# A change to a kernel

A Trainium2 kernel in Tile for eight cores. Each change is traced through the code before it is run; then its result is given, and at the end why.

## The reference

~~~python
import numpy as np
import jax
import jax.numpy as jnp
def _softmax(x, axis=-1):
    return jax.nn.softmax(x, axis=axis)
def _gelu(x):
    return jax.nn.gelu(x, approximate=True)
def _silu(x):
    return jax.nn.silu(x)
def _sigmoid(x):
    return jax.nn.sigmoid(x)
def _layernorm(x, axis=-1, eps=1e-5):
    m = jnp.mean(x, axis=axis, keepdims=True)
    v = jnp.var(x, axis=axis, keepdims=True)
    return (x - m) / jnp.sqrt(v + eps)
def _scatter_add(tgt, idx, src, axis=0):
    return tgt.at[idx].add(src)
def _segment_sum(src, seg, n):
    return jax.ops.segment_sum(src, seg, n)
kernel_name = 'mk_adj_resnorm_d2_adj_128_c4e846'
def setup_float32(seed: int = 0):
    np.random.seed(seed)
    _w = jnp.asarray
    def _rec_inputs():
        import jax
        import jax.numpy as jnp
        _gk = jax.random.key(0)
        x = -0.0003929 + 0.9999 * jax.random.normal(jax.random.fold_in(_gk, 1), (16, 1024, 128), jnp.float32)
        _a = jax.random.bernoulli(jax.random.fold_in(_gk, 2), 0.015625, (1024, 1024))
        _a = jnp.logical_or(_a, jnp.swapaxes(_a, -1, -2))
        _a = jnp.logical_or(_a, jnp.eye(1024, dtype=bool))
        _af = _a.astype(jnp.float32)
        _af = _af * jax.random.uniform(jax.random.fold_in(_gk, 3), (1024, 1024), jnp.float32, 0.05, 0.00012207)
        adj = _af
        return x, adj
    x, adj = _rec_inputs()
    def _L0_gnn_setup():
        import jax, jax.numpy as jnp
        import numpy as np
        key = jax.random.key(0)
        k1, k2, k3, k4 = jax.random.split(key, 4)
        B, N, F_in, F_out = (16, 8192, 128, 128)
        x = jax.random.normal(k1, (B, N, F_in), dtype=jnp.float32)
        adj = jax.random.uniform(k2, (N, N), dtype=jnp.float32) / N
        stdv = 1.0 / np.sqrt(F_in)
        weight = jax.random.uniform(k3, (F_in, F_out), dtype=jnp.float32, minval=-stdv, maxval=stdv)
        bias = jax.random.uniform(k4, (F_out,), dtype=jnp.float32, minval=-stdv, maxval=stdv)
        return {'x': x, 'adj': adj, 'weight': weight, 'bias': bias}
    _L0_gnn_all = _L0_gnn_setup()
    _L0_gnn_in = {k: v for k, v in _L0_gnn_all.items() if k in ('weight', 'bias', )}
    del _L0_gnn_all
    def _L1_gnn_setup():
        import jax, jax.numpy as jnp
        import numpy as np
        B, N, D = (32, 1024, 128)
        TIME_STEP = 5
        key = jax.random.key(0)
        ks = jax.random.split(key, 12)
        s2 = 1.0 / np.sqrt(2 * D)
        s1 = 1.0 / np.sqrt(D)
        return {'input': jax.random.normal(ks[0], (B, N, D), jnp.float32), 'in_matrix': jax.random.uniform(ks[1], (N, N), jnp.float32), 'out_matrix': jax.random.uniform(ks[2], (N, N), jnp.float32), 'w3_w': jax.random.normal(ks[3], (D, 2 * D), jnp.float32) * s2, 'w3_b': jnp.zeros((D,), jnp.float32), 'u3_w': jax.random.normal(ks[4], (D, D), jnp.float32) * s1, 'u3_b': jnp.zeros((D,), jnp.float32), 'w4_w': jax.random.normal(ks[5], (D, 2 * D), jnp.float32) * s2, 'w4_b': jnp.zeros((D,), jnp.float32), 'w5_w': jax.random.normal(ks[6], (D, 2 * D), jnp.float32) * s2, 'w5_b': jnp.zeros((D,), jnp.float32), 'u5_w': jax.random.normal(ks[7], (D, D), jnp.float32) * s1, 'u5_b': jnp.zeros((D,), jnp.float32), 'time_step': TIME_STEP}
    _L1_gnn_all = _L1_gnn_setup()
    _L1_gnn_in = {k: v for k, v in _L1_gnn_all.items() if k in ('w3_w', 'w3_b', 'u3_w', 'u3_b', 'w4_w', 'w4_b', 'w5_w', 'w5_b', 'u5_w', 'u5_b', )}
    del _L1_gnn_all
    return {
        "x": x,
        "adj": adj,
        "L0_gnn_weight": _L0_gnn_in["weight"],
        "L0_gnn_bias": _L0_gnn_in["bias"],
        "L1_gnn_w3_w": _L1_gnn_in["w3_w"],
        "L1_gnn_w3_b": _L1_gnn_in["w3_b"],
        "L1_gnn_u3_w": _L1_gnn_in["u3_w"],
        "L1_gnn_u3_b": _L1_gnn_in["u3_b"],
        "L1_gnn_w4_w": _L1_gnn_in["w4_w"],
        "L1_gnn_w4_b": _L1_gnn_in["w4_b"],
        "L1_gnn_w5_w": _L1_gnn_in["w5_w"],
        "L1_gnn_w5_b": _L1_gnn_in["w5_b"],
        "L1_gnn_u5_w": _L1_gnn_in["u5_w"],
        "L1_gnn_u5_b": _L1_gnn_in["u5_b"],
    }
def reference_float32(x, adj, L0_gnn_weight, L0_gnn_bias, L1_gnn_w3_w, L1_gnn_w3_b, L1_gnn_u3_w, L1_gnn_u3_b, L1_gnn_w4_w, L1_gnn_w4_b, L1_gnn_w5_w, L1_gnn_w5_b, L1_gnn_u5_w, L1_gnn_u5_b):
    import jax
    import jax.numpy as jnp
    def _L0_gnn_ref(x, adj, weight, bias):
        import jax, jax.numpy as jnp
        import numpy as np
        support = jnp.einsum('bnf,fo->bno', x, weight)
        output = jnp.einsum('nm,bmo->bno', adj, support)
        return output + bias
    def _L1_gnn_ref(input, in_matrix, out_matrix, w3_w, w3_b, u3_w, u3_b, w4_w, w4_b, w5_w, w5_b, u5_w, u5_b, time_step):
        import jax, jax.numpy as jnp
        import numpy as np
        B, N, D = (32, 1024, 128)
        TIME_STEP = 5
        def step(h, _):
            m_in = jnp.einsum('nm,bmd->bnd', in_matrix, h)
            m_out = jnp.einsum('nm,bmd->bnd', out_matrix, h)
            av = jnp.concatenate([m_in, m_out], axis=-1)
            u3 = h @ u3_w.T + u3_b
            z = jax.nn.sigmoid(av @ w3_w.T + w3_b + u3)
            r = jax.nn.sigmoid(av @ w4_w.T + w4_b + u3)
            hv = jnp.tanh(av @ w5_w.T + w5_b + (r * h @ u5_w.T + u5_b))
            h = (1.0 - z) * h + z * hv
            return (h, None)
        h, _ = jax.lax.scan(step, input, None, length=time_step)
        return h
    x = _layernorm(x + _L0_gnn_ref(x, adj, L0_gnn_weight, L0_gnn_bias), axis=-1)
    x = _layernorm(x + _L1_gnn_ref(x, adj, adj, L1_gnn_w3_w, L1_gnn_w3_b, L1_gnn_u3_w, L1_gnn_u3_b, L1_gnn_w4_w, L1_gnn_w4_b, L1_gnn_w5_w, L1_gnn_w5_b, L1_gnn_u5_w, L1_gnn_u5_b, 5), axis=-1)
    return x
def setup_inputs():
    return {k: jnp.asarray(v).astype(jnp.bfloat16) for k, v in setup_float32(0).items()}
def reference(**inputs):
    out = reference_float32(**{k: v.astype(jnp.float32) for k, v in inputs.items()})
    return jax.tree.map(lambda v: v.astype(jnp.bfloat16), out)
~~~

## The kernel

This version passes the check below.

~~~python
import concourse.bass as bass
from concourse import mybir
from concourse.kernels.custom_comms.operand import get_peer_info
from concourse.libnrt import PhysicalAddress, logical_to_physical_core_id
from concourse.masks import make_identity
BF16 = mybir.dt.bfloat16
F32 = mybir.dt.float32
ACTF = mybir.ActivationFunctionType
ALU = mybir.AluOpType
ET = mybir.EngineType
N = 1024
D = 128
KB = 8
STEPS = 5
EPS = 1e-5
def rank_address(arm, rank):
    logical = arm.logical - arm.logical % 8 + rank
    return PhysicalAddress.from_phys(logical_to_physical_core_id(logical, arm.node_id_4), node_id=arm.node_id_4)
def input_shard_spec():
    return {"x": (("core_a", "core_b", "hbm"), None, None)}
def kernel(tc, ins, outs):
    nc = tc.nc
    out = outs[0]
    x = ins["x"]
    with (
        tc.sbuf_pool(name="const", bufs=1) as const,
        tc.sbuf_pool(name="work", bufs=2) as work,
        tc.sbuf_pool(name="state", bufs=1) as state,
        tc.psum_pool(name="pbig", bufs=3) as pbig,
        tc.psum_pool(name="prz", bufs=2) as prz,
        tc.psum_pool(name="phv", bufs=2) as phv,
        tc.psum_pool(name="ptr", bufs=1) as ptr,
    ):
        adjT = [const.tile([128, KB, 512], BF16, name=f"adjT{j}") for j in range(2)]
        xs = [const.tile([128, KB, D], BF16, name=f"x{b}") for b in range(2)]
        def load_adj(i):
            nc.sync.dma_start_transpose(out=adjT[i // 2][:, :, (i % 2) * 256 : (i % 2 + 1) * 256], in_=ins["adj"][i * 256 : (i + 1) * 256, :])
        w0 = const.tile([128, D], BF16, name="w0")
        brow = const.tile([1, D], BF16, name="brow")
        wsb = {}
        for k in ("w3_w", "w4_w", "w5_w", "u3_w", "u5_w"):
            wsb[k] = const.tile([128, 256 if k[0] == "w" else 128], BF16, name=k)
        load_adj(0)
        nc.sync.dma_start(out=xs[0][:], in_=x[0].rearrange("(k p) d -> p k d", p=128))
        load_adj(1)
        nc.scalar.dma_start(out=w0[:], in_=ins["L0_gnn_weight"][:, :])
        nc.scalar.dma_start(out=brow[:], in_=ins["L0_gnn_bias"].rearrange("(o d) -> o d", o=1))
        load_adj(2)
        nc.sync.dma_start(out=xs[1][:], in_=x[1].rearrange("(k p) d -> p k d", p=128))
        load_adj(3)
        for k in ("w3_w", "w4_w", "w5_w", "u3_w", "u5_w"):
            nc.sync.dma_start(out=wsb[k][:], in_=ins["L1_gnn_" + k][:, :])
        bcol = {}
        for k in ("w3_b", "w4_b", "w5_b", "u3_b", "u5_b"):
            t = const.tile([128, 1], BF16, name=k)
            nc.sync.dma_start(out=t[:], in_=ins["L1_gnn_" + k].rearrange("(p o) -> p o", o=1))
            bcol[k] = t
        ident = const.tile([128, 128], BF16, name="ident")
        make_identity(nc, ident[:])
        nident = const.tile([128, 128], BF16, name="nident")
        nc.vector.tensor_scalar(nident[:], ident[:], -1.0, None, op0=ALU.mult)
        ones = const.tile([1, 128], BF16, name="ones")
        nc.vector.memset(ones[:], 1.0)
        brow4 = const.tile([1, 4, D], BF16, name="brow4")
        for i in range(4):
            nc.vector.tensor_copy(brow4[:, i, :], brow[:])
        eps = const.tile([128, 1], F32, name="eps")
        nc.vector.memset(eps[:], EPS)
        neghalf = const.tile([128, 8], F32, name="neghalf")
        nc.vector.memset(neghalf[:], -0.5)
        center = const.tile([128, 128], BF16, name="center")
        nc.vector.tensor_scalar(center[:], ident[:], 1.0 / D, None, op0=ALU.subtract)
        bz = const.tile([128, 1], F32, name="bz")
        nc.gpsimd.tensor_add(bz[:], bcol["w3_b"][:], bcol["u3_b"][:])
        br = const.tile([128, 1], F32, name="br")
        nc.gpsimd.tensor_add(br[:], bcol["w4_b"][:], bcol["u3_b"][:])
        bh = const.tile([128, 1], F32, name="bh")
        nc.gpsimd.tensor_add(bh[:], bcol["w5_b"][:], bcol["u5_b"][:])
        wT = const.tile([128, 5, 128], BF16, name="wT")
        def prep_weights():
            pw = prz.tile([128, 512], F32, name="rz")
            pw2 = prz.tile([128, 512], F32, name="rz")
            def grp(dst, terms):
                for i, (ap, rhs) in enumerate(terms):
                    nc.tensor.matmul(dst, lhsT=ap, rhs=rhs[:], start=(i == 0), stop=(i == len(terms) - 1))
            w3, w4, w5 = wsb["w3_w"], wsb["w4_w"], wsb["w5_w"]
            grp(pw[:, 0:128], [(w4[:, 0:128], ident), (w4[:, 128:256], ident)])
            grp(pw[:, 128:256], [(w3[:, 0:128], ident), (w3[:, 128:256], ident), (w4[:, 0:128], nident), (w4[:, 128:256], nident)])
            grp(pw[:, 256:384], [(w5[:, 0:128], ident), (w5[:, 128:256], ident)])
            grp(pw2[:, 0:128], [(wsb["u3_w"][:], ident)])
            grp(pw2[:, 128:256], [(wsb["u5_w"][:], ident)])
            nc.scalar.activation(wT[:, 0:3, :], pw[:, 0:384].rearrange("p (a d) -> p a d", a=3), ACTF.Copy)
            nc.scalar.activation(wT[:, 3:5, :], pw2[:, 0:256].rearrange("p (a d) -> p a d", a=2), ACTF.Copy)
        W4T, WDT, W5T, U3T, U5T = [wT[:, i, :] for i in range(5)]
        hN0 = [state.tile([128, KB, D], BF16, name=f"hN0_{b}") for b in range(2)]
        hN = [[state.tile([128, KB, D], BF16, name=f"hN_{b}_{i}") for i in range(2)] for b in range(2)]
        hT0 = [[state.tile([128, 512], BF16, name=f"hT0_{b}_{j}") for j in range(2)] for b in range(2)]
        curN = [hN0[0], hN0[1]]
        curT = [[hT0[b][j] for j in range(2)] for b in range(2)]
        def mm_adj(ps, src, j, ks):
            for k in ks:
                nc.tensor.matmul(ps[:], lhsT=src[:, k, :], rhs=adjT[j][:, k, :], start=(k == 0), stop=(k == KB - 1))
        def centred_norm(ps, dst, n):
            st = work.tile([128, 2, 6], F32, name="st2")
            ag = work.tile([128, 4, 2], F32, name="ag2")
            rs = work.tile([128, 4], F32, name="rs2")
            sq = work.tile([128, 128], BF16, name="sq")
            h = n // 2
            for i in range(h):
                nc.scalar.activation(sq[:], ps[:, i, :], ACTF.Square, scale=D**-0.5, accum_out=ag[:, i, 1:2])
            for i in range(h, n):
                nc.vector.bn_stats(st[:, i - h, :], ps[:, i, :])
            for i in range(h, n):
                nc.vector.bn_aggr(ag[:, i, :], st[:, i - h, :])
            nc.gpsimd.tensor_scalar(rs[:, :n], ag[:, :n, 1], EPS, None, op0=ALU.add)
            nc.gpsimd.tensor_tensor(rs[:, :n], rs[:, :n], neghalf[:, :n], op=ALU.pow)
            for i in range(h):
                nc.scalar.activation(dst[:, i, :], ps[:, i, :], ACTF.Copy, scale=rs[:, i : i + 1])
            nc.vector.tensor_mul(dst[:, h:n, :], ps[:, h:n, :], rs[:, h:n].unsqueeze(2).broadcast_to([128, n - h, 128]))
        wz = const.tile([128, 512], BF16, name="wz")
        nc.vector.memset(wz[:], 0.0)
        def warm(n):
            pw = phv.tile([128, 512], F32, name="hv")
            for _ in range(n):
                nc.tensor.matmul(pw[:], lhsT=wz[:, :128], rhs=wz[:], start=True, stop=True)
        L = {}
        def s1(b, j, h):
            if h == 0:
                py = pbig.tile([128, 512], F32, name="big")
                L[b, j] = dict(py=py, yT=work.tile([128, 512], BF16, name="yT"))
            py, yT = L[b, j]["py"], L[b, j]["yT"]
            sl = slice(256 * h, 256 * h + 256)
            for k in range(KB):
                nc.tensor.matmul(py[:, sl], lhsT=xs[b][:, k, :], rhs=adjT[j][:, k, sl], start=(k == 0), stop=(k == KB - 1))
        def ycopy(b, j):
            py, yT = L[b, j]["py"], L[b, j]["yT"]
            for h in range(2):
                sl = slice(256 * h, 256 * h + 256)
                nc.scalar.activation(yT[:, sl], py[:, sl], ACTF.Copy)
        def s2a(b, j):
            ps = prz.tile([128, 4, 128], F32, name="rz") if b == 0 else phv.tile([128, 4, 128], F32, name="hv")
            L[b, j]["ps"] = ps
            nc.tensor.matmul(ps[:], lhsT=ident[:], rhs=xs[b][:, 4 * j : 4 * j + 4, :], start=True, stop=False)
        def s2b(b, j):
            ps, yT = L[b, j]["ps"], L[b, j]["yT"]
            for i in range(4):
                nc.tensor.matmul(ps[:, i, :], lhsT=yT[:, i * 128 : (i + 1) * 128], rhs=w0[:], start=False, stop=False, skip_group_check=True)
            nc.tensor.matmul(ps[:], lhsT=ones[:], rhs=brow4[:], start=False, stop=True)
        def stats(b, j):
            ps = L[b, j]["ps"]
            st = work.tile([128, 4, 6], F32, name="st")
            ag = work.tile([128, 4, 2], F32, name="ag")
            rs = work.tile([128, 4], F32, name="rs")
            for i in reversed(range(4)):
                nc.vector.bn_stats(st[:, i, :], ps[:, i, :])
            for i in reversed(range(4)):
                nc.vector.bn_aggr(ag[:, i, :], st[:, i, :])
            if (b, j) == (1, 1):
                nc.gpsimd.tensor_scalar(rs[:], ag[:, :, 1], EPS, None, op0=ALU.add)
                nc.gpsimd.tensor_tensor(rs[:], rs[:], neghalf[:, :4], op=ALU.pow)
            else:
                nc.scalar.activation(rs[:], ag[:, :, 1], ACTF.Sqrt, bias=eps[:])
            L[b, j].update(ag=ag, rs=rs)
        def norm(b, j):
            ps, ag, rs = L[b, j]["ps"], L[b, j]["ag"], L[b, j]["rs"]
            nb = work.tile([128, 4], F32, name="nb")
            if (b, j) != (1, 1):
                nc.vector.reciprocal(rs[:], rs[:])
            nc.vector.scalar_tensor_tensor(nb[:], ag[:, :, 0], -1.0, rs[:], op0=ALU.mult, op1=ALU.mult)
            for i in range(4):
                dst = hN0[b][:, 4 * j + i, :]
                if i < 2:
                    nc.scalar.activation(dst, ps[:, i, :], ACTF.Identity, bias=nb[:, i : i + 1], scale=rs[:, i : i + 1])
                else:
                    nc.vector.tensor_scalar(dst, ps[:, i, :], rs[:, i : i + 1], nb[:, i : i + 1], op0=ALU.mult, op1=ALU.add)
        def s3(b, j):
            pt = ptr.tile([128, 512], BF16, name="tr")
            for i in range(4):
                nc.tensor.transpose(pt[:, i * 128 : (i + 1) * 128], hN0[b][:, 4 * j + i, :], ident[:])
            nc.vector.tensor_copy(hT0[b][j][:], pt[:])
        mT = [[None, None], [None, None]]
        padj = [[None, None], [None, None]]
        def adj_part(b, j, half, ks=None):
            ks = ks or range(4 * half, 4 * half + 4)
            if ks[0] == 0:
                padj[b][j] = pbig.tile([128, 512], F32, name="big")
            mm_adj(padj[b][j], curN[b], j, ks)
            if ks[-1] == KB - 1:
                mT[b][j] = work.tile([128, 512], BF16, name=f"mT{j}")
                if j == 0:
                    nc.scalar.activation(mT[b][j][:], padj[b][j][:], ACTF.Copy)
                else:
                    nc.vector.tensor_copy(mT[b][j][:], padj[b][j][:])
        G = {}
        def g1(b, j, lo=0, w=512):
            prz_t = prz.tile([128, 512], F32, name="rz")
            sl = slice(lo, lo + w)
            nc.tensor.matmul(prz_t[:, :w], lhsT=U3T, rhs=curT[b][j][:, sl], start=True, stop=False)
            nc.tensor.matmul(prz_t[:, :w], lhsT=W4T, rhs=mT[b][j][:, sl], start=False, stop=True)
            r = work.tile([128, 512], BF16, name=f"r{j}")
            nc.scalar.activation(r[:, :w], prz_t[:, :w], ACTF.Sigmoid, bias=br[:])
            G[b, j, lo] = dict(rz=prz_t, r=r)
        def g2(b, j, lo=0, w=512):
            g = G[b, j, lo]
            sl = slice(lo, lo + w)
            nc.tensor.matmul(g["rz"][:, :w], lhsT=WDT, rhs=mT[b][j][:, sl], start=False, stop=True, skip_group_check=True)
            z = work.tile([128, 512], BF16, name=f"z{j}")
            rh = work.tile([128, 512], BF16, name=f"rh{j}")
            nc.vector.tensor_mul(rh[:, :w], g["r"][:, :w], curT[b][j][:, sl])
            nc.scalar.activation(z[:, :w], g["rz"][:, :w], ACTF.Sigmoid, bias=bz[:])
            hv = phv.tile([128, 512], F32, name="hv")
            nc.tensor.matmul(hv[:, :w], lhsT=W5T, rhs=mT[b][j][:, sl], start=True, stop=False)
            g.update(z=z, rh=rh, hv=hv)
        def g3(b, j, lo=0, w=512):
            g = G[b, j, lo]
            sl = slice(lo, lo + w)
            nc.tensor.matmul(g["hv"][:, :w], lhsT=U5T, rhs=g["rh"][:, :w], start=False, stop=True)
            hvs = work.tile([128, 512], BF16, name=f"hvs{j}")
            nc.scalar.activation(hvs[:, :w], g["hv"][:, :w], ACTF.Tanh, bias=bh[:])
            d = work.tile([128, 512], BF16, name=f"d{j}")
            nc.vector.tensor_sub(d[:, :w], hvs[:, :w], curT[b][j][:, sl])
            nc.vector.tensor_mul(d[:, :w], g["z"][:, :w], d[:, :w])
            hn = work.tile([128, 512], BF16, name=f"hT_{b}_{j}")
            nc.vector.tensor_add(hn[:, :w], curT[b][j][:, sl], d[:, :w])
            g["hn"] = hn
        def g4(b, j, t):
            g = G[b, j, 0]
            pt = ptr.tile([128, 4, 128], BF16, name="tr")
            for i in range(4):
                nc.tensor.transpose(pt[:, i, :], g["hn"][:, i * 128 : (i + 1) * 128], ident[:])
            nc.vector.tensor_copy(hN[b][t % 2][:, 4 * j : 4 * j + 4, :], pt[:])
            curT[b][j] = g["hn"]
        chunks = []
        def ln2(b, j, lo=0, w=512):
            hn = G[b, j, lo]["hn"]
            nb = w // 128
            ps = pbig.tile([128, 4, 128], F32, name="big")
            for i in range(nb):
                nc.tensor.matmul(ps[:, i, :], lhsT=hn[:, i:w:nb], rhs=center[:], start=True, stop=False)
                nc.tensor.matmul(ps[:, i, :], lhsT=hT0[b][j][:, lo + i : lo + w : nb], rhs=center[:], start=False, stop=True)
            fin = state.tile([128, nb, D], BF16, name=f"fin{b}_{j}_{lo}")
            centred_norm(ps, fin, nb)
            c = len(chunks)
            every = everys[c]
            chunks.append(c)
            rows = slice(512 * j + lo, 512 * j + lo + w)
            src = fin[:].rearrange("p k d -> p (k d)")
            for arm in tc.SwitchCoreId([ET.Pool, ET.SP]):
                r = arm.logical % 8
                root = rank_address(arm, 0)
                if r != 0:
                    to = get_peer_info(arm.pa, root)
                    tcc.remote_dma(every[:, r - 1, :], src, remote_sem=tcc.sems[c], pid=to.peer_pid, routing_id=to.peer_routing_id, dma_engine_mask=to.peer_dma_mask)
                else:
                    total = sum(get_peer_info(rank_address(arm, q), root).peer_dma_mask.bit_count() for q in range(1, 8))
                    nc.sync.dma_start(out=out[b, rows, :].rearrange("(p k) d -> p (k d)", p=128), in_=src)
                    tcc.wait_entry_barrier(synchronizes=[])
                    tcc.wait_inc(tcc.sems[c], total, acquire=[every[:]])
                    o = out.rearrange("(r b) n d -> b r n d", b=2)[b, 1:8, rows, :]
                    nc.sync.dma_start(out=o.rearrange("r (p k) d -> p r (k d)", p=128), in_=every[:])
        plan = [(0, 0, 0, 512), (0, 1, 0, 512), (1, 0, 0, 512), (1, 1, 0, 256), (1, 1, 256, 256)]
        everys = [state.tile([128, 7, p[3]], BF16, name=f"every{c}") for c, p in enumerate(plan)]
        with tc.collective(replica_groups=[list(range(8))], shared_outs=[e[:] for e in everys], sems=5) as tcc:
            with tc.manual_schedule(engines={ET.PE}):
                with tc.manual_schedule(engines={ET.Activation, ET.DVE}):
                    scr = const.tile([128, 1], F32, name="scr")
                    nc.scalar.activation(scr[:], eps[:], ACTF.Sqrt)
                    warm(11)
                    s1(0, 0, 0)
                    s1(0, 0, 1)
                    ycopy(0, 0)
                    s2a(0, 0)
                    s2b(0, 0)
                    stats(0, 0)
                    s1(0, 1, 0)
                    s1(1, 0, 0)
                    s1(1, 0, 1)
                    norm(0, 0)
                    ycopy(1, 0)
                    s2a(1, 0)
                    s1(0, 1, 1)
                    s2b(1, 0)
                    stats(1, 0)
                    ycopy(0, 1)
                    s2a(0, 1)
                    s3(0, 0)
                    s1(1, 1, 0)
                    s2b(0, 1)
                    s1(1, 1, 1)
                    norm(1, 0)
                    stats(0, 1)
                    ycopy(1, 1)
                    s2a(1, 1)
                    s3(1, 0)
                    adj_part(0, 0, 0)
                    s2b(1, 1)
                    norm(0, 1)
                    nc.scalar.activation(scr[:], eps[:], ACTF.Sigmoid)
                    stats(1, 1)
                    adj_part(0, 1, 0)
                    prep_weights()
                    s3(0, 1)
                    adj_part(0, 0, 1)
                    adj_part(0, 1, 1)
                    norm(1, 1)
                pend = None
                for ph in range(2 * STEPS - 2):
                    t, Y = ph // 2, ph % 2
                    X = 1 - Y
                    g1(Y, 0)
                    adj_part(X, 0, 0)
                    g2(Y, 0)
                    g1(Y, 1)
                    adj_part(X, 1, 0)
                    if pend:
                        g4(*pend)
                        curN[pend[0]] = hN[pend[0]][pend[2] % 2]
                    g3(Y, 0)
                    g2(Y, 1)
                    if ph == 0:
                        s3(1, 1)
                    adj_part(X, 0, 1)
                    g3(Y, 1)
                    adj_part(X, 1, 1, range(4, 6))
                    g4(Y, 0, t)
                    curN[Y] = hN[Y][t % 2]
                    adj_part(X, 1, 1, range(6, 8))
                    pend = (Y, 1, t)
            g1(0, 0)
            adj_part(1, 0, 0)
            g2(0, 0)
            g1(0, 1)
            g4(*pend)
            g3(0, 0)
            adj_part(1, 0, 1)
            g2(0, 1)
            adj_part(1, 1, 0)
            ln2(0, 0)
            g3(0, 1)
            g1(1, 0)
            adj_part(1, 1, 1)
            g2(1, 0)
            ln2(0, 1)
            g1(1, 1, 0, 256)
            g3(1, 0)
            g2(1, 1, 0, 256)
            g1(1, 1, 256, 256)
            g3(1, 1, 0, 256)
            g2(1, 1, 256, 256)
            ln2(1, 0)
            g3(1, 1, 256, 256)
            ln2(1, 1, 0, 256)
            ln2(1, 1, 256, 256)
~~~

## The check

Each version is built for the chip and then run in the instruction-level simulator with its race detector on. The run must end, and the outputs must be finite and agree with the reference within bounds. A version can fail by a data race, a semaphore race, a deadlock, NaN or inf, wrong values, a read of memory that it has not written, or a refusal by the build. The simulator fills memory that was never written with NaN and refuses most reads of bytes that still belong to an earlier tile. Tile gives a tile its slot at its first write; tiles of one tag take their slots in the order in which the code first writes them, while other ready work may be reordered; a deadlock over slots is found when the kernel is built. The race detector takes semaphore waits and drains, with what follows from them, as order. Queue order serves between TensorE's matmuls and transposes, except in the row-tile case below; on another engine it does not order a compute instruction's write after an earlier compute instruction's read, whatever the distance. It also counts as data races, when nothing orders them, two engines on one PSUM bank and 32-partition quadrant, reads included; two matmuls from different row tiles of one tiling mode into one bank and quadrant; and two Pool instructions in which different Q7 cores both read or both write the same 16 partitions, the cores being counted from each operand's start partition. A wait on an engine's compute instruction covers its earlier compute instructions. Most reads of SBUF or PSUM bytes last written under another tensor's name are refused, padding included.

## Change 1, to the kernel above

~~~diff
--- before.py
+++ after.py
@@ -100,23 +100,6 @@
         def mm_adj(ps, src, j, ks):
             for k in ks:
                 nc.tensor.matmul(ps[:], lhsT=src[:, k, :], rhs=adjT[j][:, k, :], start=(k == 0), stop=(k == KB - 1))
-        def centred_norm(ps, dst, n):
-            st = work.tile([128, 2, 6], F32, name="st2")
-            ag = work.tile([128, 4, 2], F32, name="ag2")
-            rs = work.tile([128, 4], F32, name="rs2")
-            sq = work.tile([128, 128], BF16, name="sq")
-            h = n // 2
-            for i in range(h):
-                nc.scalar.activation(sq[:], ps[:, i, :], ACTF.Square, scale=D**-0.5, accum_out=ag[:, i, 1:2])
-            for i in range(h, n):
-                nc.vector.bn_stats(st[:, i - h, :], ps[:, i, :])
-            for i in range(h, n):
-                nc.vector.bn_aggr(ag[:, i, :], st[:, i - h, :])
-            nc.gpsimd.tensor_scalar(rs[:, :n], ag[:, :n, 1], EPS, None, op0=ALU.add)
-            nc.gpsimd.tensor_tensor(rs[:, :n], rs[:, :n], neghalf[:, :n], op=ALU.pow)
-            for i in range(h):
-                nc.scalar.activation(dst[:, i, :], ps[:, i, :], ACTF.Copy, scale=rs[:, i : i + 1])
-            nc.vector.tensor_mul(dst[:, h:n, :], ps[:, h:n, :], rs[:, h:n].unsqueeze(2).broadcast_to([128, n - h, 128]))
         wz = const.tile([128, 512], BF16, name="wz")
         nc.vector.memset(wz[:], 0.0)
         def warm(n):
@@ -230,37 +213,169 @@
                 nc.tensor.transpose(pt[:, i, :], g["hn"][:, i * 128 : (i + 1) * 128], ident[:])
             nc.vector.tensor_copy(hN[b][t % 2][:, 4 * j : 4 * j + 4, :], pt[:])
             curT[b][j] = g["hn"]
-        chunks = []
-        def ln2(b, j, lo=0, w=512):
-            hn = G[b, j, lo]["hn"]
-            nb = w // 128
-            ps = pbig.tile([128, 4, 128], F32, name="big")
-            for i in range(nb):
-                nc.tensor.matmul(ps[:, i, :], lhsT=hn[:, i:w:nb], rhs=center[:], start=True, stop=False)
-                nc.tensor.matmul(ps[:, i, :], lhsT=hT0[b][j][:, lo + i : lo + w : nb], rhs=center[:], start=False, stop=True)
-            fin = state.tile([128, nb, D], BF16, name=f"fin{b}_{j}_{lo}")
-            centred_norm(ps, fin, nb)
-            c = len(chunks)
+        everys = [state.tile([128, 8, 256], BF16, name=f"every{c}") for c in range(8)]
+        E = {}
+        def tail_adj(p, b, j, lo, w, half):
+            if half == 0:
+                E[p + "pb"] = pbig.tile([128, 512], F32, name="big")
+            for k in range(4 * half, 4 * half + 4):
+                nc.tensor.matmul(E[p + "pb"][:, :w], lhsT=curN[b][:, k, :], rhs=adjT[j][:, k, lo : lo + w], start=(k == 0), stop=(k == KB - 1))
+        def tail_copy(p, b, j, lo, w, eng):
+            if w == 512 or (b, j, w) not in E:
+                E[(b, j, w)] = mT[b][j] = work.tile([128, 512], BF16, name=f"mT{j}")
+            dst, src = mT[b][j][:, lo : lo + w], E[p + "pb"][:, :w]
+            if eng == "A":
+                nc.scalar.activation(dst, src, ACTF.Copy)
+            else:
+                nc.vector.tensor_copy(dst, src)
+        def tail_gate(p, b, j, lo, w, what, t):
+            last = t == STEPS - 1
+            sl = slice(lo, lo + w)
+            def sb(n):
+                return state.tile([128, w], BF16, name=p + n) if last else work.tile([128, 512], BF16, name=f"{n}{j}")
+            if what in ("g1", "w5") and p + "h" not in E:
+                E[p + "h"], E[p + "m"] = curT[b][j], mT[b][j]
+            if what == "g1":
+                E[p + "rz"] = prz.tile([128, 512], F32, name="rz")
+            h, m = E[p + "h"][:, sl], E[p + "m"][:, sl]
+            if what == "g1":
+                nc.tensor.matmul(E[p + "rz"][:, :w], lhsT=U3T, rhs=h, start=True, stop=False)
+                nc.tensor.matmul(E[p + "rz"][:, :w], lhsT=W4T, rhs=m, start=False, stop=True)
+            elif what == "ra":
+                E[p + "r"] = sb("r")
+                nc.scalar.activation(E[p + "r"][:], E[p + "rz"][:, :w], ACTF.Sigmoid, bias=br[:])
+            elif what == "wd":
+                nc.tensor.matmul(E[p + "rz"][:, :w], lhsT=WDT, rhs=m, start=False, stop=True, skip_group_check=True)
+            elif what == "za":
+                E[p + "z"] = sb("z")
+                nc.scalar.activation(E[p + "z"][:], E[p + "rz"][:, :w], ACTF.Sigmoid, bias=bz[:])
+            elif what == "rh":
+                E[p + "rh"] = sb("rh")
+                nc.vector.tensor_mul(E[p + "rh"][:], E[p + "r"][:], h)
+            elif what == "w5":
+                E[p + "hv"] = phv.tile([128, 512], F32, name="hv")
+                nc.tensor.matmul(E[p + "hv"][:, :w], lhsT=W5T, rhs=m, start=True, stop=False)
+            elif what == "u5":
+                nc.tensor.matmul(E[p + "hv"][:, :w], lhsT=U5T, rhs=E[p + "rh"][:], start=False, stop=True)
+            elif what == "ta":
+                E[p + "hvs"] = sb("hvs")
+                nc.scalar.activation(E[p + "hvs"][:], E[p + "hv"][:, :w], ACTF.Tanh, bias=bh[:])
+            elif what == "ds":
+                E[p + "d"] = sb("d")
+                nc.vector.tensor_sub(E[p + "d"][:], E[p + "hvs"][:], h)
+            elif what == "dm":
+                nc.vector.tensor_mul(E[p + "d"][:], E[p + "z"][:], E[p + "d"][:])
+            elif what == "da":
+                hn = work.tile([128, 512], BF16, name=f"hT_{b}_{j}")
+                nc.vector.tensor_add(hn[:], h, E[p + "d"][:])
+                curT[b][j] = hn
+        def tail_turn(p, b, j, t, what):
+            if what == "tp":
+                E[p + "tr"] = ptr.tile([128, 4, 128], BF16, name="tr")
+                for i in range(4):
+                    nc.tensor.transpose(E[p + "tr"][:, i, :], curT[b][j][:, i * 128 : (i + 1) * 128], ident[:])
+            else:
+                nc.vector.tensor_copy(hN[b][t % 2][:, 4 * j : 4 * j + 4, :], E[p + "tr"][:])
+                curN[b] = hN[b][t % 2]
+        def tail_norm(c, g, b, j, lo, off, what):
+            p = f"N{c}_"
             every = everys[c]
-            chunks.append(c)
-            rows = slice(512 * j + lo, 512 * j + lo + w)
-            src = fin[:].rearrange("p k d -> p (k d)")
-            for arm in tc.SwitchCoreId([ET.Pool, ET.SP]):
-                r = arm.logical % 8
-                root = rank_address(arm, 0)
-                if r != 0:
-                    to = get_peer_info(arm.pa, root)
-                    tcc.remote_dma(every[:, r - 1, :], src, remote_sem=tcc.sems[c], pid=to.peer_pid, routing_id=to.peer_routing_id, dma_engine_mask=to.peer_dma_mask)
+            src = every[:, 0, :]
+            if what == "mm":
+                ps = E[p + "ps"] = pbig.tile([128, 4, 128], F32, name="big") if c in BIG else ptr.tile([128, 4, 128], F32, name="tr")
+                terms = [(curT[b][j], lo), (hT0[b][j], lo), (E[g + "d"], off)]
+                for i in range(2):
+                    for n, (t, o) in enumerate(terms):
+                        nc.tensor.matmul(ps[:, i, :], lhsT=t[:, o + i : o + 256 : 2], rhs=center[:], start=(n == 0), stop=(n == 2))
+                E[p + "ag"] = state.tile([128, 2, 2], F32, name=p + "ag")
+                E[p + "rs"] = state.tile([128, 2], F32, name=p + "rs")
+                return
+            ps, ag, rs = E[p + "ps"], E[p + "ag"], E[p + "rs"]
+            if what == "sq":
+                sq = work.tile([128, 128], BF16, name="sq")
+                nc.scalar.activation(sq[:], ps[:, 0, :], ACTF.Square, scale=D**-0.5, accum_out=ag[:, 0, 1:2])
+            elif what == "bn":
+                E[p + "st"] = state.tile([128, 6], F32, name=p + "st")
+                nc.vector.bn_stats(E[p + "st"][:], ps[:, 1, :])
+            elif what == "ag":
+                nc.vector.bn_aggr(ag[:, 1, :], E[p + "st"][:])
+            elif what == "pa":
+                if c < POOL_NORMS:
+                    nc.gpsimd.tensor_scalar(rs[:], ag[:, :, 1], EPS, None, op0=ALU.add)
                 else:
-                    total = sum(get_peer_info(rank_address(arm, q), root).peer_dma_mask.bit_count() for q in range(1, 8))
-                    nc.sync.dma_start(out=out[b, rows, :].rearrange("(p k) d -> p (k d)", p=128), in_=src)
-                    tcc.wait_entry_barrier(synchronizes=[])
-                    tcc.wait_inc(tcc.sems[c], total, acquire=[every[:]])
-                    o = out.rearrange("(r b) n d -> b r n d", b=2)[b, 1:8, rows, :]
-                    nc.sync.dma_start(out=o.rearrange("r (p k) d -> p r (k d)", p=128), in_=every[:])
-        plan = [(0, 0, 0, 512), (0, 1, 0, 512), (1, 0, 0, 512), (1, 1, 0, 256), (1, 1, 256, 256)]
-        everys = [state.tile([128, 7, p[3]], BF16, name=f"every{c}") for c, p in enumerate(plan)]
-        with tc.collective(replica_groups=[list(range(8))], shared_outs=[e[:] for e in everys], sems=5) as tcc:
+                    nc.scalar.activation(rs[:], ag[:, :, 1], ACTF.Sqrt, bias=eps[:])
+            elif what == "pw":
+                if c < POOL_NORMS:
+                    nc.gpsimd.tensor_tensor(rs[:], rs[:], neghalf[:, :2], op=ALU.pow)
+                else:
+                    nc.vector.reciprocal(rs[:], rs[:])
+            elif what == "nm":
+                nc.vector.tensor_mul(src.rearrange("p (k d) -> p k d", d=D), ps[:, :2, :], rs[:].unsqueeze(2).broadcast_to([128, 2, 128]))
+            elif what == "sd":
+                rows = slice(512 * j + lo, 512 * j + lo + 256)
+                for arm in tc.SwitchCoreId([ET.Pool, ET.SP]):
+                    r = arm.logical % 8
+                    root = rank_address(arm, 0)
+                    if r != 0:
+                        to = get_peer_info(arm.pa, root)
+                        tcc.remote_dma(every[:, r, :], src, remote_sem=tcc.sems[c], pid=to.peer_pid, routing_id=to.peer_routing_id, dma_engine_mask=to.peer_dma_mask)
+                    else:
+                        total = sum(get_peer_info(rank_address(arm, q), root).peer_dma_mask.bit_count() for q in range(1, 8))
+                        tcc.wait_entry_barrier(synchronizes=[])
+                        tcc.wait_inc(tcc.sems[c], total, acquire=[every[:, 1:, :]])
+                        o = out.rearrange("(r b) n d -> b r n d", b=2)[b, :, rows, :]
+                        nc.sync.dma_start(out=o.rearrange("r (p k) d -> p r (k d)", p=128), in_=every[:])
+        GATES = {
+            "A0": (0, 0, 0, 512, 3), "A1": (0, 1, 0, 512, 3), "B0": (1, 0, 0, 512, 3), "B1": (1, 1, 0, 512, 3),
+            "LA0": (0, 0, 0, 512, 4), "LA1": (0, 1, 0, 512, 4), "LB0": (1, 0, 0, 512, 4),
+            "LB10": (1, 1, 0, 256, 4), "LB11": (1, 1, 256, 256, 4),
+        }
+        PRODUCTS = {
+            "Bj0": (1, 0, 0, 512), "Bj1": (1, 1, 0, 512), "Aj0": (0, 0, 0, 512), "Aj1": (0, 1, 0, 512),
+            "LBj0": (1, 0, 0, 512), "LBj10": (1, 1, 0, 256), "LBj11": (1, 1, 256, 256),
+        }
+        NORMS = [
+            ("LA0_", 0, 0, 0, 0), ("LA0_", 0, 0, 256, 256), ("LA1_", 0, 1, 0, 0), ("LA1_", 0, 1, 256, 256),
+            ("LB0_", 1, 0, 0, 0), ("LB0_", 1, 0, 256, 256), ("LB10_", 1, 1, 0, 0), ("LB11_", 1, 1, 256, 0),
+        ]
+        BIG = (1, 4, 5, 6, 7)
+        POOL_NORMS = 6
+        def tail_op(name, eng, pend):
+            p, what = name.rsplit("_", 1) if "_" in name else ("", name)
+            if what == "tbl":
+                nc.scalar.activation(scr[:], eps[:], ACTF.Sqrt)
+            elif p == "B1p":
+                tail_turn(p, pend[0], pend[1], pend[2], what)
+            elif p[0] == "N":
+                tail_norm(int(p[1:]), *NORMS[int(p[1:])], what)
+            elif p in PRODUCTS:
+                b, j, lo, w = PRODUCTS[p]
+                if what == "mc":
+                    tail_copy(p + "_", b, j, lo, w, eng)
+                else:
+                    tail_adj(p + "_", b, j, lo, w, int(what[1]))
+            elif what in ("tp", "tc"):
+                b, j, lo, w, t = GATES[p]
+                tail_turn(p + "_", b, j, t, what)
+            else:
+                b, j, lo, w, t = GATES[p]
+                tail_gate(p + "_", b, j, lo, w, what, t)
+        TAIL = """
+            A0_g1:P A0_w5:P A0_ra:A A1_w5:P Bj0_a0:P A0_rh:V A0_u5:P B1p_tp:P A0_ta:A A0_wd:P B1p_tc:V A1_g1:P A0_za:A A0_ds:V Bj1_a0:P A1_ra:A
+            A0_dm:V A0_da:V Bj0_a1:P A1_rh:V A1_u5:P Bj0_mc:A A0_tp:P A1_wd:P A1_ta:A A0_tc:V Bj1_a1:P A1_za:A A1_ds:V Aj0_a0:P Bj1_mc:V A1_dm:V
+            B0_g1:P A1_da:V B1_g1:P B0_ra:A A1_tp:P B1_ra:A B0_w5:P A1_tc:V B0_wd:P B0_rh:V Aj1_a0:P B0_za:A B1_rh:V B0_u5:P B1_w5:P B0_ta:A Aj0_a1:P
+            B0_ds:V B1_u5:P B0_dm:V Aj0_mc:A B1_wd:P Aj1_a1:P B0_da:V B1_ta:A B1_za:A B1_ds:V LA0_g1:P Aj1_mc:V LA0_w5:P LA0_ra:A B1_dm:V B0_tp:P
+            LA1_g1:P B0_tc:V LA0_rh:V LA0_wd:P LBj0_a0:P B1_da:V LA0_za:A LA1_ra:A LA0_u5:P B1_tp:P LA1_rh:V LA0_ta:A LA1_w5:P B1_tc:V LA1_wd:P
+            LA1_u5:P LA0_ds:V LA1_za:A LBj0_a1:P LA0_dm:V LA1_ta:A N0_mm:P LA1_ds:V LBj0_mc:A N1_mm:P N0_bn:V N0_sq:A LB0_g1:P N0_ag:V N1_bn:V N1_sq:A
+            N0_pa:G N1_ag:V LB0_w5:P LA1_dm:V N0_pw:G LB0_ra:A LBj10_a0:P N1_pa:G LBj11_a0:P N0_nm:V N1_pw:G LB0_rh:V N2_mm:P N0_sd:G LB0_u5:P N2_bn:V
+            N2_sq:A LB0_wd:P LB0_ta:A N2_ag:V LBj10_a1:P N1_nm:V N2_pa:G N2_pw:G LB0_za:A LBj11_a1:P LB0_ds:V LBj10_mc:A N1_sd:G N2_nm:V LB10_g1:P
+            LB0_dm:V N2_sd:G N3_mm:P LBj11_mc:V LB10_ra:A N4_mm:P N3_bn:V N3_sq:A LB11_g1:P N3_ag:V LB10_rh:V N4_sq:A N5_mm:P N3_pa:G N4_bn:V
+            LB11_ra:A N3_pw:G N4_ag:V LB11_w5:P LB11_rh:V N5_sq:A LB11_wd:P N5_bn:V LB10_wd:P N4_pa:G N3_nm:V LB11_u5:P N4_pw:G LB10_za:A LB10_w5:P
+            N5_ag:V LB10_u5:P LB11_ta:A N3_sd:G N4_nm:V LB10_ta:A LB11_ds:V LB11_za:A N4_sd:G LB10_ds:V N5_pa:G tbl:A LB11_dm:V N5_pw:G LB10_dm:V
+            N7_mm:P N5_nm:V N6_mm:P N7_sq:A N7_bn:V N5_sd:G N6_bn:V N6_sq:A N6_ag:V N7_ag:V N6_pa:A N7_pa:A N6_pw:V N6_nm:V N7_pw:V N6_sd:G N7_nm:V
+            N7_sd:G
+        """.split()
+        with tc.collective(replica_groups=[list(range(8))], shared_outs=[e[:] for e in everys], sems=8) as tcc:
             with tc.manual_schedule(engines={ET.PE}):
                 with tc.manual_schedule(engines={ET.Activation, ET.DVE}):
                     scr = const.tile([128, 1], F32, name="scr")
@@ -304,7 +419,7 @@
                     adj_part(0, 1, 1)
                     norm(1, 1)
                 pend = None
-                for ph in range(2 * STEPS - 2):
+                for ph in range(2 * STEPS - 4):
                     t, Y = ph // 2, ph % 2
                     X = 1 - Y
                     g1(Y, 0)
@@ -326,28 +441,8 @@
                     curN[Y] = hN[Y][t % 2]
                     adj_part(X, 1, 1, range(6, 8))
                     pend = (Y, 1, t)
-            g1(0, 0)
-            adj_part(1, 0, 0)
-            g2(0, 0)
-            g1(0, 1)
-            g4(*pend)
-            g3(0, 0)
-            adj_part(1, 0, 1)
-            g2(0, 1)
-            adj_part(1, 1, 0)
-            ln2(0, 0)
-            g3(0, 1)
-            g1(1, 0)
-            adj_part(1, 1, 1)
-            g2(1, 0)
-            ln2(0, 1)
-            g1(1, 1, 0, 256)
-            g3(1, 0)
-            g2(1, 1, 0, 256)
-            g1(1, 1, 256, 256)
-            g3(1, 1, 0, 256)
-            g2(1, 1, 256, 256)
-            ln2(1, 0)
-            g3(1, 1, 256, 256)
-            ln2(1, 1, 0, 256)
-            ln2(1, 1, 256, 256)
+            with tc.manual_schedule(engines={ET.PE, ET.Activation, ET.DVE, ET.Pool}):
+                curT[pend[0]][pend[1]] = G[pend[0], pend[1], 0]["hn"]
+                for op in TAIL:
+                    name, eng = op.split(":")
+                    tail_op(name, eng, pend)
~~~

### Trace

1. The diff, hunk by hunk.
 - `centred_norm` goes, with tags `st2`, `ag2`, `rs2`.
 - `ln2` goes. `everys` becomes eight tiles [128, 8, 256], and `tail_*` helpers and three tables come in. They use `big`, `rz`, `hv`, `tr`, the `work` tags `mT`, `r`, `z`, `rh`, `hvs`, `d`, `sq`, `hT_b_j`, and new `state` names.
 - The collective takes `sems=8` in place of 5.
 - The phase loop runs 6 phases instead of 8.
 - The old tail gives way to a loop over `TAIL`, under `manual_schedule` of PE, Activation, DVE and Pool.

2. State after the loop. Phase 5 has t=2, Y=1, X=0.
 - `g4` of (0,1,2) ran there, so both `curT[0]` tiles are step-2 values, and `adj_part(0, …)` left `mT[0]` ready for step 3.
 - `pend` is (1,1,2). Its transpose is not done, but `curT[pend[0]][pend[1]] = G[...]["hn"]` sets the column state.
 - `B1p_tp`/`B1p_tc` write the upper half of `hN[1][0]`. `Bj0_a1`, reading blocks 4–7, comes after `B1p_tc`, while `Bj0_a0` reads 0–3, written by `g4(1,0,2)`. The cut of two phases is made up by the A and B entries at t=3.

3. Which h and m does each gate see? They are captured at the first `g1` or `w5`.
 - `A1_w5` precedes `A1_g1` and captures step-2 state, before `A1_da` and `Aj1_mc`.
 - `LA0_g1` follows `A0_da` and `Aj0_mc`; `LA1_g1` follows `A1_da` and `Aj1_mc`; `B0_g1` and `B1_g1` follow `Bj0_mc` and `Bj1_mc`; `LB0_g1` follows `LBj0_mc`.
 - `LBj10_mc` makes one `mT1` tile under key (1,1,256), and `LBj11_mc` fills its upper half. `LB10_g1` reads columns 0–255 after the first, `LB11_g1` columns 256–511 after the second. No half is read unwritten.

4. Gate order inside the list.
 - A0: g1, w5, ra, rh, u5, ta, wd, za, ds, dm, da.
 - B1: g1, ra, rh, w5, u5, wd, ta, za, ds, dm, da. 
 - LB11: g1, ra, w5, rh, wd, u5, ta, ds, za, dm. 
 - LB10: g1, ra, rh, wd, za, w5, u5, ta, ds, dm.
 In all nine gates `ra` precedes `wd`, which adds onto the sum that `ra` reads, and `dm` follows both `za` and `ds`. The start=False matmuls add in a bank that no other group has touched since its `start=True`, so the written bits stand.

5. Could PSUM slots deadlock?
 - `rz`, 2 slots: A0, A1, B0, B1, LA0, LA1, LB0, LB10, LB11. `LB10_g1` needs `LA1_za` and `LB11_g1` needs `LB0_za`; both are listed earlier.
 - `hv`, 2 slots: LB0, LB11, LB10 at the end. `LB11_w5` needs `LA1_ta`, `LB10_w5` needs `LB0_ta`; both earlier.
 - `tr`, 1 slot: B1p, A0, A1, B0, B1, N0, N2, N3. `N2_mm` follows `N0_nm`; `N3_mm` follows `N2_nm`.
 - `big`, 3 slots: Bj0, Bj1, Aj0, Aj1, LBj0, N1, LBj10, LBj11, N4, N5, N7, N6. `N4_mm` needs `N1_nm`, `N5_mm` needs `LBj10_mc`, `N7_mm` needs `LBj11_mc`, `N6_mm` needs `N4_nm`; all earlier.
 Every wait points backwards in the list, so the four forced queues can follow it.

6. `work` slots. `mT0` is taken by Bj0, Aj0, LBj0; the last reuses Bj0's, whose readers `B0_g1`, `B0_w5`, `B0_wd` precede it. `hT_b_j` gets only one more tile at t=3, in the slot of t=1. The last step's `r`, `z`, `rh`, `hvs`, `d` are `state` tiles of their own names. The added SBUF is about 20 KiB of these plus 4 KiB of `everys`, far below 208 KiB.

7. Row-state transposes. `A0_tc` writes `hN[0][1]`, and `Aj0_a0` follows it; `Aj0_a1` follows `A1_tc`. `LBj0_a0` follows `B0_tc`, `LBj0_a1` follows `B1_tc`. The old contents of `hN[·][1]` belong to t=1 and are no longer needed.

8. Is the sum in `tail_norm` right? The terms are `curT`, `hT0` and `E[g + "d"]`, each through `center`. The last step has no `da`, so `curT` is still h after step 4 of five and d is z·(hv − h): the sum is x plus the new h. For N7, `curT` is read from 256 and LB11's [128, 256] d from 0; index `o + i : o + 256 : 2` gives 128 columns. Partition p, k maps to row lo+2p+k, as `(p k)` does at the output. N6 and N7 follow `LB10_dm` and `LB11_dm`.

9. Statistics. `sq` writes `ag[:, 0, 1]`, `ag` writes `ag[:, 1, :]`; only `ag[:, :, 1]` is read, so the unwritten `ag[:, 0, 0]` is harmless. `N6_ag` and `N7_ag` precede `N6_pa`. Pool's power and the Sqrt plus reciprocal both give the inverse deviation. Pool reads SBUF only. `nm` has one PSUM operand and reads `ps[:, :2, :]`, exactly what the matmuls wrote. The second group's first flag clears bits, not the data of the first, as the Trainium skill's PSUM page states.

10. Do Scalar's `sq` and Vector's `bn` collide on one bank? They read different columns of the same bank, and the Trainium skill's PSUM page counts that as a collision. Forced order per engine does not remove dependencies: `BankOverlapTracker` serializes two engines on one bank of a tensor. The suspicion ends there.

11. The exchange.
 - `nm` writes `every[:, 0, :]` on each core; the remote write goes to the root's `every[:, r, :]`, r from 1 to 7. These bytes are disjoint, so the root's own Vector write meets no peer's write.
 - The root waits `tcc.wait_inc(tcc.sems[c], total, acquire=[every[:, 1:, :]])`, and its own slice is ordered by the tracked Vector write, before the DMA of `every[:]`.
 - Eight chunks use eight semaphores, one each, and `total` is formed as before. The output view is [128, 8, 256] on both sides.
 - The removed local output DMA is replaced by slice 0 for r=0.

12. Does a blocking wait on the root close a cycle? Peers' sends depend only on their own compute and the entry barrier, and each chunk's `nm` precedes its `sd`. How `SwitchCoreId` is handled inside a manual region of Pool is not printed, and nothing printed makes it fail.

13. Weighing. No fault was found in order, slots, indices or bytes. The riskiest new access is the root's DMA of a shared tile whose slice 0 is local; the `acquire` line plus the tracked Vector write closes it. The forecast is a pass, with residual doubt over the switch block inside the manual Pool order.

Verdict before the run: it passes the check (chance of passing: 80 in 100).

### Result

The version passed the check.

## Why change 1 passed

A near version gave wrong values:

~~~text
AssertionError: relative error 3.444496e-02 > 2e-2
assert 0.03444495648340242 < 0.02
~~~

From that version to this one:

~~~diff
--- before.py
+++ after.py
@@ -443,4 +443,5 @@
                     pend = (Y, 1, t)
             with tc.manual_schedule(engines={ET.PE, ET.Activation, ET.DVE, ET.Pool}):
+                curT[pend[0]][pend[1]] = G[pend[0], pend[1], 0]["hn"]
                 for op in TAIL:
                     name, eng = op.split(":")
~~~

The place that the near version shows to be able to break is the hand-over from the shortened loop to `TAIL`. The loop ends with `pend = (Y, 1, t)`, that is (1, 1, 2). Only `g4` sets `curT[b][j] = g["hn"]`, and for this tile `g4` never runs; `B1p_tp` and `B1p_tc` replace its transpose, but neither sets `curT`. The line `curT[pend[0]][pend[1]] = G[pend[0], pend[1], 0]["hn"]` does it.

The near version differs by that line alone. There `curT[1][1]` still names the tile of t=1. `B1p_tp` and `B1p_tc` then put its transpose into the upper half of `hN[1][0]`, which `Bj0_a1` and `Bj1_a1` read, and `B1_g1` captures it as `h` for the B1 gates. Nodes 512–1023 of batch 1 lose one of five updates, and their neighbours' products use the old state. All of it is written, finite data, so the run ends in the value comparison: relative error 0.0344 against 0.02. Tile releases a tile only after all its accessors, so the t=1 bytes were still held at those reads; the message does not name them.

The deciding rule comes from the code: a Python name decides which tile an instruction reads, and Tile orders accesses to that tile without knowing which step was meant.

The trace in hindsight. The forecast was right. Step 2 decided it: it found the missing transpose of (1,1,2) and quoted the `curT` line, though it did not follow that line to `B1_g1`. Steps 3 and 5 recount correctly: captures, and the reuse order of `rz`, `hv`, `tr` and `big`. Step 6's 20 KiB and 4 KiB also hold.

Step 12 is false in "a blocking wait on the root": `wait_inc` here has no `block_collective=True`, so it executes nothing and holds no engine; the root's later accesses to `every[:, 1:, :]`, here the output DMA, wait for the count.

Step 12 left the handling of `SwitchCoreId` inside the manual Pool region as unprinted; the pass settles that it builds and runs in the simulator. A run on a chip: not run.

To carry over. When a loop is cut short and its deferred last operation is split into new pieces, list every Python name the old operation rebound, such as `curT`, and find the line that rebinds each before its first new reader.
